# Dense pass: earlier x loads, GELU interleaved with the layer evacuations, and the final normalisation written straight to the store buffer

A Trainium2 kernel in raw Bass, reviewed for correctness before it was run.

## The reference

~~~python
import numpy as np
import jax
import jax.numpy as jnp
def _softmax(x, axis=-1):
    return jax.nn.softmax(x, axis=axis)
def _gelu(x):
    return jax.nn.gelu(x, approximate=True)
def _silu(x):
    return jax.nn.silu(x)
def _sigmoid(x):
    return jax.nn.sigmoid(x)
def _layernorm(x, axis=-1, eps=1e-05):
    m = jnp.mean(x, axis=axis, keepdims=True)
    v = jnp.var(x, axis=axis, keepdims=True)
    return (x - m) / jnp.sqrt(v + eps)
def _scatter_add(tgt, idx, src, axis=0):
    return tgt.at[idx].add(src)
def _segment_sum(src, seg, n):
    return jax.ops.segment_sum(src, seg, n)
kernel_name = 'mk_gnn_resnorm_d4_gnn_r64_679e37'
def setup_inputs(seed: int=0):
    np.random.seed(seed)
    _w = jnp.asarray
    def _rec_inputs():
        import jax
        import jax.numpy as jnp
        _gk = jax.random.key(seed)
        x = -8.776e-05 + 1 * jax.random.normal(jax.random.fold_in(_gk, 1), (20000, 256), jnp.float32)
        src = jax.random.randint(jax.random.fold_in(_gk, 2), (5000,), 0, 20000, jnp.int32)
        dst = jnp.minimum((20000 * jax.random.uniform(jax.random.fold_in(_gk, 3), (5000,)) ** 2.0).astype(jnp.int32), 19999)
        _o = jnp.argsort(dst, stable=True)
        src = src[_o]
        dst = dst[_o]
        edge_attr_64 = 0.000189758 + 1.00013 * jax.random.normal(jax.random.fold_in(_gk, 11), (5000, 64), jnp.float32)
        return (x, src, dst, edge_attr_64)
    x, src, dst, edge_attr_64 = _rec_inputs()
    def _L0_gnn_setup():
        import jax, jax.numpy as jnp
        import numpy as np
        N = 20000
        E = 5000
        IN = 256
        H = 4
        C = 64
        D = H * C
        LN_EPS = 1e-05
        key = jax.random.key(seed)
        ks = jax.random.split(key, 8)
        w = lambda k, sh: jax.random.normal(k, sh, jnp.float32) * 0.05
        return {'x': jax.random.normal(ks[0], (N, IN), jnp.float32), 'edge_index': jax.random.randint(ks[1], (2, E), 0, N, dtype=jnp.int32), 'Wq': w(ks[2], (IN, D)), 'bq': jnp.zeros((D,), jnp.float32), 'Wk': w(ks[3], (IN, D)), 'bk': jnp.zeros((D,), jnp.float32), 'Wv': w(ks[4], (IN, D)), 'bv': jnp.zeros((D,), jnp.float32), 'Wskip': w(ks[5], (IN, D)), 'bskip': jnp.zeros((D,), jnp.float32), 'gamma': jnp.ones((D,), jnp.float32), 'beta_ln': jnp.zeros((D,), jnp.float32)}
    _L0_gnn_all = _L0_gnn_setup()
    _L0_gnn_in = {k: v for k, v in _L0_gnn_all.items() if k in ('Wq', 'bq', 'Wk', 'bk', 'Wv', 'bv', 'Wskip', 'bskip', 'gamma', 'beta_ln')}
    del _L0_gnn_all
    def _L1_gnn_setup():
        import jax, jax.numpy as jnp
        import numpy as np
        N, E = (50000, 12500)
        HID, EDIM, HEADS = (256, 64, 8)
        C = HID // HEADS
        NEG_SLOPE = 0.2
        LN_EPS = 1e-05
        def _gat_block(x, edge_index, edge_attr, W, W_e, att_src, att_dst, att_edge, bias, gamma, beta):
            n = x.shape[0]
            src, dst = (edge_index[0], edge_index[1])
            xp = (x @ W).reshape(n, HEADS, C)
            a_src = jnp.einsum('nhc,hc->nh', xp, att_src)
            a_dst = jnp.einsum('nhc,hc->nh', xp, att_dst)
            ep = (edge_attr @ W_e).reshape(-1, HEADS, C)
            a_edge = jnp.einsum('ehc,hc->eh', ep, att_edge)
            alpha = a_src[src] + a_dst[dst] + a_edge
            alpha = jax.nn.leaky_relu(alpha, NEG_SLOPE)
            m = jax.ops.segment_max(alpha, dst, num_segments=n)
            m = jnp.where(jnp.isfinite(m), m, 0.0)
            ea = jnp.exp(alpha - m[dst])
            den = jax.ops.segment_sum(ea, dst, num_segments=n)
            attn = ea / (den[dst] + 1e-16)
            msg = xp[src] * attn[:, :, None]
            out = jax.ops.segment_sum(msg, dst, num_segments=n)
            h = out.reshape(n, HEADS * C) + bias
            y = x + h
            mu = jnp.mean(y, axis=-1, keepdims=True)
            var = jnp.var(y, axis=-1, keepdims=True)
            return (y - mu) * jax.lax.rsqrt(var + LN_EPS) * gamma + beta
        key = jax.random.key(seed)
        ks = jax.random.split(key, 12)
        s = 1.0 / np.sqrt(HID)
        se = 1.0 / np.sqrt(EDIM)
        return {'x': jax.random.normal(ks[0], (N, HID), jnp.float32), 'edge_index': jax.random.randint(ks[1], (2, E), 0, N, jnp.int32), 'edge_attr': jax.random.normal(ks[2], (E, EDIM), jnp.float32), 'W': jax.random.uniform(ks[3], (HID, HEADS * C), jnp.float32, -s, s), 'W_e': jax.random.uniform(ks[4], (EDIM, HEADS * C), jnp.float32, -se, se), 'att_src': jax.random.normal(ks[5], (HEADS, C), jnp.float32) * 0.1, 'att_dst': jax.random.normal(ks[6], (HEADS, C), jnp.float32) * 0.1, 'att_edge': jax.random.normal(ks[7], (HEADS, C), jnp.float32) * 0.1, 'bias': jnp.zeros((HEADS * C,), jnp.float32), 'gamma': jnp.ones((HID,), jnp.float32), 'beta': jnp.zeros((HID,), jnp.float32)}
    _L1_gnn_all = _L1_gnn_setup()
    _L1_gnn_in = {k: v for k, v in _L1_gnn_all.items() if k in ('W', 'W_e', 'att_src', 'att_dst', 'att_edge', 'bias', 'gamma', 'beta')}
    del _L1_gnn_all
    def _L2_gnn_setup():
        import jax, jax.numpy as jnp
        import numpy as np
        N_NODES = 50000
        N_EDGES = 12500
        IN_CH = 256
        HID_CH = 256
        OUT_CH = 256
        N_LAYERS = 3
        key = jax.random.key(seed)
        ks = jax.random.split(key, 8)
        s_in = 1.0 / np.sqrt(IN_CH)
        s_h = 1.0 / np.sqrt(HID_CH)
        return {'x': jax.random.normal(ks[0], (N_NODES, IN_CH), dtype=jnp.float32), 'W_in': jax.random.normal(ks[1], (IN_CH, HID_CH), dtype=jnp.float32) * s_in, 'b_in': jnp.zeros((HID_CH,), dtype=jnp.float32), 'W_agg': jax.random.normal(ks[2], (N_LAYERS, HID_CH, HID_CH), dtype=jnp.float32) * s_h, 'W_self': jax.random.normal(ks[3], (N_LAYERS, HID_CH, HID_CH), dtype=jnp.float32) * s_h, 'b_hid': jnp.zeros((N_LAYERS, HID_CH), dtype=jnp.float32), 'W_out': jax.random.normal(ks[4], (HID_CH, OUT_CH), dtype=jnp.float32) * s_h, 'b_out': jnp.zeros((OUT_CH,), dtype=jnp.float32), 'edge_index': jax.random.randint(ks[5], (2, N_EDGES), 0, N_NODES, dtype=jnp.int64)}
    _L2_gnn_all = _L2_gnn_setup()
    _L2_gnn_in = {k: v for k, v in _L2_gnn_all.items() if k in ('W_in', 'b_in', 'W_agg', 'W_self', 'b_hid', 'W_out', 'b_out')}
    del _L2_gnn_all
    def _L3_gnn_setup():
        import jax, jax.numpy as jnp
        import numpy as np
        N_NODES = 50000
        def _gcn_layer(h_in, W, b, src, dst, norm_edge, n_nodes):
            h = h_in @ W
            msg = h[src] * norm_edge[:, None]
            agg = jax.ops.segment_sum(msg, dst, num_segments=n_nodes)
            return agg + b
        key = jax.random.key(seed)
        ks = jax.random.split(key, 8)
        n, c_in, c_out = (N_NODES, 256, 256)
        hid = 2 * c_out
        E = 12500
        x = jax.random.normal(ks[0], (n, c_in), dtype=jnp.float32)
        edge_index = jax.random.randint(ks[1], (2, E), 0, n, dtype=jnp.int64)
        def glorot(k, fan_in, fan_out):
            s = jnp.sqrt(6.0 / (fan_in + fan_out)).astype(jnp.float32)
            return jax.random.uniform(k, (fan_in, fan_out), jnp.float32, -s, s)
        return {'x': x, 'edge_index': edge_index, 'W1': glorot(ks[2], c_in, hid), 'b1': jnp.zeros((hid,), jnp.float32), 'W2': glorot(ks[3], hid, hid), 'b2': jnp.zeros((hid,), jnp.float32), 'W3': glorot(ks[4], hid, c_out), 'b3': jnp.zeros((c_out,), jnp.float32)}
    _L3_gnn_all = _L3_gnn_setup()
    _L3_gnn_in = {k: v for k, v in _L3_gnn_all.items() if k in ('W1', 'b1', 'W2', 'b2', 'W3', 'b3')}
    del _L3_gnn_all
    return {'x': x, 'src': src, 'dst': dst, 'edge_attr_64': edge_attr_64, 'L0_gnn_Wq': _L0_gnn_in['Wq'], 'L0_gnn_bq': _L0_gnn_in['bq'], 'L0_gnn_Wk': _L0_gnn_in['Wk'], 'L0_gnn_bk': _L0_gnn_in['bk'], 'L0_gnn_Wv': _L0_gnn_in['Wv'], 'L0_gnn_bv': _L0_gnn_in['bv'], 'L0_gnn_Wskip': _L0_gnn_in['Wskip'], 'L0_gnn_bskip': _L0_gnn_in['bskip'], 'L0_gnn_gamma': _L0_gnn_in['gamma'], 'L0_gnn_beta_ln': _L0_gnn_in['beta_ln'], 'L1_gnn_W': _L1_gnn_in['W'], 'L1_gnn_W_e': _L1_gnn_in['W_e'], 'L1_gnn_att_src': _L1_gnn_in['att_src'], 'L1_gnn_att_dst': _L1_gnn_in['att_dst'], 'L1_gnn_att_edge': _L1_gnn_in['att_edge'], 'L1_gnn_bias': _L1_gnn_in['bias'], 'L1_gnn_gamma': _L1_gnn_in['gamma'], 'L1_gnn_beta': _L1_gnn_in['beta'], 'L2_gnn_W_in': _L2_gnn_in['W_in'], 'L2_gnn_b_in': _L2_gnn_in['b_in'], 'L2_gnn_W_agg': _L2_gnn_in['W_agg'], 'L2_gnn_W_self': _L2_gnn_in['W_self'], 'L2_gnn_b_hid': _L2_gnn_in['b_hid'], 'L2_gnn_W_out': _L2_gnn_in['W_out'], 'L2_gnn_b_out': _L2_gnn_in['b_out'], 'L3_gnn_W1': _L3_gnn_in['W1'], 'L3_gnn_b1': _L3_gnn_in['b1'], 'L3_gnn_W2': _L3_gnn_in['W2'], 'L3_gnn_b2': _L3_gnn_in['b2'], 'L3_gnn_W3': _L3_gnn_in['W3'], 'L3_gnn_b3': _L3_gnn_in['b3']}
def reference(x, src, dst, edge_attr_64, L0_gnn_Wq, L0_gnn_bq, L0_gnn_Wk, L0_gnn_bk, L0_gnn_Wv, L0_gnn_bv, L0_gnn_Wskip, L0_gnn_bskip, L0_gnn_gamma, L0_gnn_beta_ln, L1_gnn_W, L1_gnn_W_e, L1_gnn_att_src, L1_gnn_att_dst, L1_gnn_att_edge, L1_gnn_bias, L1_gnn_gamma, L1_gnn_beta, L2_gnn_W_in, L2_gnn_b_in, L2_gnn_W_agg, L2_gnn_W_self, L2_gnn_b_hid, L2_gnn_W_out, L2_gnn_b_out, L3_gnn_W1, L3_gnn_b1, L3_gnn_W2, L3_gnn_b2, L3_gnn_W3, L3_gnn_b3):
    import jax
    import jax.numpy as jnp
    def _L0_gnn_ref(x, edge_index, Wq, bq, Wk, bk, Wv, bv, Wskip, bskip, gamma, beta_ln):
        import jax, jax.numpy as jnp
        import numpy as np
        N = 20000
        E = 5000
        IN = 256
        H = 4
        C = 64
        D = H * C
        LN_EPS = 1e-05
        src = edge_index[0]
        dst = edge_index[1]
        q = (x @ Wq + bq).reshape(N, H, C)
        k = (x @ Wk + bk).reshape(N, H, C)
        v = (x @ Wv + bv).reshape(N, H, C)
        scale = 1.0 / jnp.sqrt(jnp.float32(C))
        alpha = jnp.einsum('ehc,ehc->eh', q[dst], k[src]) * scale
        m = jax.ops.segment_max(alpha, dst, num_segments=N)
        m = jnp.where(jnp.isfinite(m), m, 0.0)
        a = jnp.exp(alpha - m[dst])
        denom = jax.ops.segment_sum(a, dst, num_segments=N)
        a = a / (denom[dst] + 1e-16)
        msg = a[:, :, None] * v[src]
        agg = jax.ops.segment_sum(msg, dst, num_segments=N)
        out = agg.reshape(N, D) + (x @ Wskip + bskip)
        out = jax.nn.gelu(out, approximate=False)
        mu = jnp.mean(out, axis=-1, keepdims=True)
        var = jnp.var(out, axis=-1, keepdims=True)
        out = (out - mu) * jax.lax.rsqrt(var + LN_EPS) * gamma + beta_ln
        return out
    def _L1_gnn_ref(x, edge_index, edge_attr, W, W_e, att_src, att_dst, att_edge, bias, gamma, beta):
        import jax, jax.numpy as jnp
        import numpy as np
        N, E = (50000, 12500)
        HID, EDIM, HEADS = (256, 64, 8)
        C = HID // HEADS
        NEG_SLOPE = 0.2
        LN_EPS = 1e-05
        def _gat_block(x, edge_index, edge_attr, W, W_e, att_src, att_dst, att_edge, bias, gamma, beta):
            n = x.shape[0]
            src, dst = (edge_index[0], edge_index[1])
            xp = (x @ W).reshape(n, HEADS, C)
            a_src = jnp.einsum('nhc,hc->nh', xp, att_src)
            a_dst = jnp.einsum('nhc,hc->nh', xp, att_dst)
            ep = (edge_attr @ W_e).reshape(-1, HEADS, C)
            a_edge = jnp.einsum('ehc,hc->eh', ep, att_edge)
            alpha = a_src[src] + a_dst[dst] + a_edge
            alpha = jax.nn.leaky_relu(alpha, NEG_SLOPE)
            m = jax.ops.segment_max(alpha, dst, num_segments=n)
            m = jnp.where(jnp.isfinite(m), m, 0.0)
            ea = jnp.exp(alpha - m[dst])
            den = jax.ops.segment_sum(ea, dst, num_segments=n)
            attn = ea / (den[dst] + 1e-16)
            msg = xp[src] * attn[:, :, None]
            out = jax.ops.segment_sum(msg, dst, num_segments=n)
            h = out.reshape(n, HEADS * C) + bias
            y = x + h
            mu = jnp.mean(y, axis=-1, keepdims=True)
            var = jnp.var(y, axis=-1, keepdims=True)
            return (y - mu) * jax.lax.rsqrt(var + LN_EPS) * gamma + beta
        return _gat_block(x, edge_index, edge_attr, W, W_e, att_src, att_dst, att_edge, bias, gamma, beta)
    def _L2_gnn_ref(x, W_in, b_in, W_agg, W_self, b_hid, W_out, b_out, edge_index):
        import jax, jax.numpy as jnp
        import numpy as np
        N_NODES = 50000
        N_EDGES = 12500
        IN_CH = 256
        HID_CH = 256
        OUT_CH = 256
        N_LAYERS = 3
        n = x.shape[0]
        dst = edge_index[0]
        src = edge_index[1]
        n_layers = W_agg.shape[0]
        h = x @ W_in + b_in
        deg = jax.ops.segment_sum(jnp.ones_like(dst, dtype=h.dtype), dst, num_segments=n)
        deg = jnp.maximum(deg, 1.0)[:, None]
        for l in range(n_layers):
            agg = jax.ops.segment_sum(h[src], dst, num_segments=n) / deg
            h = jax.nn.relu(agg @ W_agg[l] + h @ W_self[l] + b_hid[l])
        return h @ W_out + b_out
    def _L3_gnn_ref(x, edge_index, W1, b1, W2, b2, W3, b3):
        import jax, jax.numpy as jnp
        import numpy as np
        N_NODES = 50000
        def _gcn_layer(h_in, W, b, src, dst, norm_edge, n_nodes):
            h = h_in @ W
            msg = h[src] * norm_edge[:, None]
            agg = jax.ops.segment_sum(msg, dst, num_segments=n_nodes)
            return agg + b
        n = x.shape[0]
        loops = jnp.arange(n, dtype=edge_index.dtype)
        src = jnp.concatenate([edge_index[0], loops])
        dst = jnp.concatenate([edge_index[1], loops])
        deg = jax.ops.segment_sum(jnp.ones_like(dst, dtype=x.dtype), dst, num_segments=n)
        dinv = jnp.where(deg > 0, jax.lax.rsqrt(deg), 0.0)
        norm_edge = dinv[src] * dinv[dst]
        h = x
        for W, b in ((W1, b1), (W2, b2), (W3, b3)):
            h = jax.nn.relu(_gcn_layer(h, W, b, src, dst, norm_edge, n))
        return h
    edge_index = jnp.stack([src, dst])
    x = _layernorm(x + _L0_gnn_ref(x, edge_index, L0_gnn_Wq, L0_gnn_bq, L0_gnn_Wk, L0_gnn_bk, L0_gnn_Wv, L0_gnn_bv, L0_gnn_Wskip, L0_gnn_bskip, L0_gnn_gamma, L0_gnn_beta_ln), axis=-1)
    x = _layernorm(x + _L1_gnn_ref(x, edge_index, edge_attr_64, L1_gnn_W, L1_gnn_W_e, L1_gnn_att_src, L1_gnn_att_dst, L1_gnn_att_edge, L1_gnn_bias, L1_gnn_gamma, L1_gnn_beta), axis=-1)
    x = _layernorm(x + _L2_gnn_ref(x, L2_gnn_W_in, L2_gnn_b_in, L2_gnn_W_agg, L2_gnn_W_self, L2_gnn_b_hid, L2_gnn_W_out, L2_gnn_b_out, edge_index), axis=-1)
    x = _layernorm(x + _L3_gnn_ref(x, edge_index, L3_gnn_W1, L3_gnn_b1, L3_gnn_W2, L3_gnn_b2, L3_gnn_W3, L3_gnn_b3), axis=-1)
    return x
_drawn_inputs = setup_inputs
def setup_inputs(seed=0):
    import zlib
    import numpy as np
    out = dict(_drawn_inputs(seed))
    spreads = {'L0_gnn_bq': (0.0, 0.8),
     'L0_gnn_bk': (0.0, 2.0),
     'L0_gnn_bv': (0.0, 0.1),
     'L0_gnn_bskip': (0.0, 0.1),
     'L0_gnn_gamma': (1.0, 0.2),
     'L0_gnn_beta_ln': (0.0, 0.1),
     'L1_gnn_bias': (0.0, 0.1),
     'L1_gnn_gamma': (1.0, 0.2),
     'L1_gnn_beta': (0.0, 0.1),
     'L2_gnn_b_in': (0.0, 0.1),
     'L2_gnn_b_hid': (0.0, 0.1),
     'L2_gnn_b_out': (0.0, 0.1),
     'L3_gnn_b1': (0.0, 0.1),
     'L3_gnn_b2': (0.0, 0.1),
     'L3_gnn_b3': (0.0, 0.1)}
    factors = {'edge_attr_64': 8.0,
     'L1_gnn_W_e': 8.0,
     'L1_gnn_att_src': 200.0,
     'L1_gnn_att_dst': 200.0,
     'L1_gnn_att_edge': 8.0}
    for name, (base, spread) in spreads.items():
        noise = np.random.default_rng([zlib.crc32(name.encode()), seed]).standard_normal(out[name].shape)
        drawn = base * np.exp(spread * noise) if base else spread * noise
        out[name] = jnp.asarray(drawn.astype(out[name].dtype))
    for name, factor in factors.items():
        out[name] = (out[name] * factor).astype(out[name].dtype)
    return out
~~~

## The kernel before

This version passed the check below.

Parts that the change does not touch are left out, as marked.

~~~python
from contextlib import ExitStack
import concourse.bass as bass
from concourse import mybir
F32 = mybir.dt.float32
I32 = mybir.dt.int32
U32 = mybir.dt.uint32
BF16 = mybir.dt.bfloat16
ALU = mybir.AluOpType
ACT = mybir.ActivationFunctionType
AX = mybir.AxisListType
P = 128
R = 125
J = 4
C = R * J
D = 256
DB = D // P
EPS = 1e-5
BIG = 1e30
def rows_of(table, n):
    return table[bass.ds(n * C, C), :].rearrange("(j p) d -> p j d", p=R)
def wide(row, j=J):
    return row.unsqueeze(1).broadcast_to([row.shape[0], j, row.shape[1]])
def wait(e, s, value):
    e.wait_ge(s, value)
    e.nop(nofuse=True)
def transposes(e, K, out, rows, blocks, width=P):
    for k in range(blocks):
# ... lines 28 to 30 left out
    return last
def product_T(e, out, w, m, xT, blocks, first=True, last=True):
    for k in range(blocks):
        mm = e.matmul(out, w[:, k, m * P:(m + 1) * P], xT[:, k, :],
                      start=first and k == 0, stop=last and k == blocks - 1)
    return mm
def product_rows(e, out, w, xT, blocks, aggT=None, ident=None):
    for j in range(J):
# ... lines 39 to 42 left out
        else:
            for m in range(DB):
                half = out[0:R, j, m * P:(m + 1) * P]
                for k in range(blocks):
                    e.matmul(half, xT[:, k, j * R:(j + 1) * R], w[:, k, m * P:(m + 1) * P],
                             start=k == 0, stop=False)
                mm = e.matmul(half, aggT[:, m, j * R:(j + 1) * R], ident[:, :], start=False, stop=True)
    return mm
def agg_rows(e, out, aggT, ident):
# ... lines 52 to 54 left out
    return mm
def ln_stats(e, L, t, src):
    for j in range(J):
        ins = e.bn_stats(L["stats"][:, j, :], src[:, j, :])
# ... lines 59 to 62 left out
    ins.then_inc(L["s_var"], 1)
def ln_scale(e, L, t, src, dst):
    e.wait_ge(L["s_rstd"], t)
    for j in range(J):
# ... lines 67 to 69 left out
def ln_affine(e, L, t, src, gamma, plus, dst):
# ... lines 71 to 79 left out
    return ins
def ln_vector(e, K, L, t, src, dst):
    ln_stats(e, L, t, src)
    return ln_scale(e, L, t, src, dst)
def ln_pool(e, K, L, t):
    wait(e, L["s_var"], t)
# ... lines 86 to 94 left out
def scopes(nc, ctx, name):
    def sb(n, s, d=F32):
        return ctx.enter_context(nc.sbuf_tensor(f"{name}_{n}", s, d))
    def ps(n, s, d=F32):
        return ctx.enter_context(nc.psum_tensor(f"{name}_{n}", s, d))
    sems = []
    def sem(n):
        sems.append(nc.alloc_semaphore(name=f"{name}_{n}"))
        return sems[-1]
    def done():
        if sems:
            nc.clear_and_free_semaphores(sems)
            nc.all_engine_barrier()
    ctx.callback(done)
    return sb, ps, sem
def load_constants(nc, K, A):
    mats = {"Wq": A["L0_gnn_Wq"], "Wk": A["L0_gnn_Wk"], "Wv": A["L0_gnn_Wv"], "Wskip": A["L0_gnn_Wskip"],
            "W": A["L1_gnn_W"], "W_in": A["L2_gnn_W_in"], "W_out": A["L2_gnn_W_out"],
            "W1": A["L3_gnn_W1"], "W2": A["L3_gnn_W2"], "W3": A["L3_gnn_W3"]}
    for l in range(3):
        mats[f"Wagg{l}"] = A["L2_gnn_W_agg"][l]
        mats[f"Wself{l}"] = A["L2_gnn_W_self"][l]
    cols = {"bq": A["L0_gnn_bq"], "bk": A["L0_gnn_bk"], "bv": A["L0_gnn_bv"], "b_in": A["L2_gnn_b_in"],
            "b1": A["L3_gnn_b1"], "b2": A["L3_gnn_b2"]}
    for l in range(3):
        cols[f"b_hid{l}"] = A["L2_gnn_b_hid"][l]
    rows = {"bskip": A["L0_gnn_bskip"], "gamma0": A["L0_gnn_gamma"], "beta0": A["L0_gnn_beta_ln"],
            "bias1": A["L1_gnn_bias"], "gamma1": A["L1_gnn_gamma"], "beta1": A["L1_gnn_beta"],
            "b_out": A["L2_gnn_b_out"], "b3": A["L3_gnn_b3"]}
    sb = K["sb"]
    for n, m in mats.items():
        K[n] = sb(n, [P, m.shape[0] // P, m.shape[1]])
    for n, m in cols.items():
        K[n] = sb(n, [P, m.shape[0] // P])
    for n, m in rows.items():
        K[n] = sb(n, [R, m.shape[0]])
    K["ident"] = sb("ident", [P, P])
    K["mhalf"] = sb("mhalf", [R, J])
    with ExitStack() as ctx:
        sem = scopes(nc, ctx, "const")[2]
        s_w, s_i0, s_i1 = sem("s_w"), sem("s_i0"), sem("s_i1")
        block = ctx.enter_context(nc.Block())
        @block.sync
        def _(e):
            for n, m in mats.items():
                e.dma_start(K[n][:, :, :], m.rearrange("(k p) n -> p k n", p=P)).then_inc(s_w, 16)
            for n, m in cols.items():
                e.dma_start(K[n][:, :], m.rearrange("(k p) -> p k", p=P),
                            allow_slow_non_contiguous=True).then_inc(s_w, 16)
            for n, m in rows.items():
                e.dma_start(K[n][:, :], m.unsqueeze(0).broadcast_to([R, m.shape[0]])).then_inc(s_w, 16)
            e.wait_ge(s_w, 16 * (len(mats) + len(cols) + len(rows)))
        @block.gpsimd
        def _(e):
            e.memset(K["mhalf"][:, :], -0.5)
            e.memset(K["ident"][:, :], 0.0).then_inc(s_i0, 1)
            e.wait_ge(s_i0, 1)
            e.affine_select(out=K["ident"][:, :], in_=K["ident"][:, :], compare_op=ALU.not_equal, fill=1.0,
                            base=0, pattern=[[-1, P]], channel_multiplier=1).then_inc(s_i1, 1)
def dense(nc, K, A, N):
    chunks = N // C
    RING = 2
    with ExitStack() as ctx:
        sb, ps, sem = scopes(nc, ctx, "dense")
        xr, xb, u = sb("xr", [R, J, D]), sb("xb", [R, J, D]), sb("u", [R, J, D])
        v = sb("v", [R, J, D])
        x1, x2, x3 = sb("x1", [R, J, D]), sb("x2", [R, J, D]), sb("x3", [R, J, D])
        t3, o, z = sb("t3", [R, J, D]), sb("o", [R, J, D]), sb("z", [R, J, D])
        xT, x2T, x3T = sb("xT", [P, DB, C]), sb("x2T", [P, DB, C]), sb("x3T", [P, DB, C])
        h = [sb(f"h{i}", [P, DB, C]) for i in range(2)]
        g1, g2 = sb("g1", [P, 2 * DB, C]), sb("g2", [P, 2 * DB, C])
        pF = ps("pF", [P, DB, 512])
        pG = ps("pG", [P, J, D])
        pO = ps("pO", [P, J, D])
        ring = ps("ring", [P, RING, 512])
        LF, LB = ln_buffers(sb, sem, "front"), ln_buffers(sb, sem, "back")
        s_x, s_xT, s_xTc, s_skip = sem("s_x"), sem("s_xT"), sem("s_xTc"), sem("s_skip")
        s_u, s_g, s_xb0, s_t0 = sem("s_u"), sem("s_g"), sem("s_xb0"), sem("s_t0")
        s_x1, s_y, s_xb1, s_t1 = sem("s_x1"), sem("s_y"), sem("s_xb1"), sem("s_t1")
        s_x2, s_x2T, s_x2Tc = sem("s_x2"), sem("s_x2T"), sem("s_x2Tc")
        s_mm, s_ev = sem("s_mm"), sem("s_ev")
        s_o, s_oa, s_ob, s_x3, s_x3T, s_x3Tc = (sem("s_o"), sem("s_oa"), sem("s_ob"), sem("s_x3"),
                                                sem("s_x3T"), sem("s_x3Tc"))
        s_z, s_za, s_zr, s_zb, s_out, s_st = (sem("s_z"), sem("s_za"), sem("s_zr"), sem("s_zb"),
                                              sem("s_out"), sem("s_st"))
        s_out0 = sem("s_out0")
        groups = [(K["W_in"], x2T, DB, m, K["b_in"], h[0], False) for m in range(DB)]
        for l in range(3):
            groups += [(K[f"Wself{l}"], h[l % 2], DB, m, K[f"b_hid{l}"], h[(l + 1) % 2], True)
                       for m in range(DB)]
        hL = h[1]
        G2 = len(groups)
        groups += [(K["W1"], x3T, DB, m, K["b1"], g1, True) for m in range(2 * DB)]
        groups += [(K["W2"], g1, 2 * DB, m, K["b2"], g2, True) for m in range(2 * DB)]
        G = len(groups)
        block = ctx.enter_context(nc.Block())
        @block.sync
        def _(e):
            e.dma_start(xr[:], rows_of(A["x"], 0)).then_inc(s_x, 16)
            with e.Fori(0, chunks - 1) as c:
                wait(e, s_t0, c + 1)
                e.dma_start(xr[:], rows_of(A["x"], c + 1)).then_inc(s_x, 16)
                wait(e, s_out, c + 1)
                e.dma_start(rows_of(A["out"], c), o[:]).then_inc(s_st, 16)
            e.wait_ge(s_out, chunks)
            e.dma_start(rows_of(A["out"], chunks - 1), o[:]).then_inc(s_st, 16)
            e.wait_ge(s_st, 16 * chunks + 1)
        def pe_front_x(e, c):
            wait(e, s_x, 16 * c + 16)
            transposes(e, K, pF, xr, DB).then_inc(s_xT, 1)
        def pe_front_skip(e, c):
            wait(e, s_xTc, c + 1)
            product_rows(e, pG, K["Wskip"], xT, DB).then_inc(s_skip, 1)
        def pe_front_x2(e, c):
            wait(e, s_x2, c + 1)
            transposes(e, K, pF, x2, DB).then_inc(s_x2T, 1)
        def pe_group(e, c, g):
            w, xin, nb, m, _, _, _ = groups[g]
            first_of_layer = g == 0 or groups[g - 1][1] is not xin
            wait(e, s_ev, c * G + (RING + g if first_of_layer else g + 1))
            product_T(e, ring[:, g % RING, 0:C], w, m, xin, nb).then_inc(s_mm, 1)
        def pe_back_1(e, c):
            wait(e, s_x2Tc, c + 1)
            for g in range(G2):
                pe_group(e, c, g)
            wait(e, s_ev, c * G + G2 + RING)
            product_rows(e, pO, K["W_out"], hL, DB).then_inc(s_o, 1)
        def pe_back_2(e, c):
            wait(e, s_x3, c + 1)
            transposes(e, K, pF, x3, DB).then_inc(s_x3T, 1)
            wait(e, s_x3Tc, c + 1)
            for g in range(G2, G):
                pe_group(e, c, g)
            wait(e, s_ev, c * G + G + RING)
            product_rows(e, pO, K["W3"], g2, 2 * DB).then_inc(s_z, 1)
        @block.tensor
        def _(e):
            pe_front_x(e, 0)
            pe_front_skip(e, 0)
            pe_front_x2(e, 0)
            with e.Fori(0, chunks - 1) as c:
                e.wait_ge(s_x2Tc, c + 1)
                pe_front_x(e, c + 1)
                pe_front_skip(e, c + 1)
                pe_back_1(e, c)
                pe_back_2(e, c)
                pe_front_x2(e, c + 1)
            pe_back_1(e, chunks - 1)
            pe_back_2(e, chunks - 1)
        def act_evac(e, c, g):
            _, _, _, m, bias, out, relu = groups[g]
            e.wait_ge(s_mm, c * G + g + 1)
            e.activation(out[:, m, :], ring[:, g % RING, 0:C], ACT.Relu if relu else ACT.Identity,
                         bias=bias[:, m:m + 1]).then_inc(s_ev, 1)
        def act_front_x(e, c):
            e.wait_ge(s_xT, c + 1)
            e.activation(xT[:, :, :], pF[:, :, 0:C], ACT.Copy).then_inc(s_xTc, 1)
        def act_gelu(e, c):
            e.wait_ge(s_u, c + 1)
            e.activation(v[:, :, :], u[:, :, :], ACT.Gelu).then_inc(s_g, 1)
        def act_front_x2(e, c):
            e.wait_ge(s_x2T, c + 1)
            e.activation(x2T[:, :, :], pF[:, :, 0:C], ACT.Copy).then_inc(s_x2Tc, 1)
        @block.scalar
        def _(e):
            e.sem_inc(s_ev, RING)
            act_front_x(e, 0)
            act_gelu(e, 0)
            act_front_x2(e, 0)
            def act_back_1(c):
                for g in range(G2):
                    act_evac(e, c, g)
            def act_back_2(c):
                e.wait_ge(s_x3T, c + 1)
                e.activation(x3T[:, :, :], pF[:, :, 0:C], ACT.Copy).then_inc(s_x3Tc, 1)
                for g in range(G2, G):
                    act_evac(e, c, g)
            def act_final(c):
                e.wait_ge(s_za, c + 1)
                e.activation(z[:, :, :], z[:, :, :], ACT.Relu).then_inc(s_zr, 1)
            with e.Fori(0, chunks - 1) as c:
                act_front_x(e, c + 1)
                act_gelu(e, c + 1)
                act_back_1(c)
                act_back_2(c)
                act_final(c)
                act_front_x2(e, c + 1)
            act_back_1(chunks - 1)
            act_back_2(chunks - 1)
            act_final(chunks - 1)
        def dve_front_u(e, c):
            e.drain()
            e.wait_ge(s_skip, c + 1)
            e.tensor_tensor(u[:, :, :], pG[0:R, :, :], wide(K["bskip"][:, :]), ALU.add).then_inc(s_u, 1)
        def dve_front_1(e, c):
            e.wait_ge(s_g, c + 1)
            ln_stats(e, LF, 4 * c + 1, v)
            wait(e, s_xb0, c + 1)
            ln_affine(e, LF, 4 * c + 1, v, K["gamma0"], xb, u).then_inc(s_t0, 1)
            e.wait_ge(s_t0, c + 1)
            ln_vector(e, K, LF, 4 * c + 2, u, x1).then_inc(s_x1, 1)
        def dve_front_2(e, c):
            e.wait_ge(s_x1, c + 1)
            e.tensor_tensor(v[:, :, :], x1[:, :, :], wide(K["bias1"][:, :]), ALU.add).then_inc(s_y, 1)
            e.wait_ge(s_y, c + 1)
            ln_stats(e, LF, 4 * c + 3, v)
            wait(e, s_xb1, c + 1)
            ln_affine(e, LF, 4 * c + 3, v, K["gamma1"], xb, u).then_inc(s_t1, 1)
            e.wait_ge(s_t1, c + 1)
            ln_vector(e, K, LF, 4 * c + 4, u, x2).then_inc(s_x2, 1)
        def dve_back_1(e, c):
            e.drain()
            e.wait_ge(s_o, c + 1)
            e.tensor_tensor(t3[:, :, :], pO[0:R, :, :], wide(K["b_out"][:, :]), ALU.add).then_inc(s_oa, 1)
            e.wait_ge(s_oa, c + 1)
            e.tensor_tensor(t3[:, :, :], t3[:, :, :], x2[:, :, :], ALU.add).then_inc(s_ob, 1)
            e.wait_ge(s_ob, c + 1)
            ln_vector(e, K, LB, 2 * c + 1, t3, x3).then_inc(s_x3, 1)
        def dve_back_2(e, c):
            e.drain()
            e.wait_ge(s_z, c + 1)
            e.tensor_tensor(z[:, :, :], pO[0:R, :, :], wide(K["b3"][:, :]), ALU.add).then_inc(s_za, 1)
            e.wait_ge(s_zr, c + 1)
            e.tensor_tensor(t3[:, :, :], z[:, :, :], x3[:, :, :], ALU.add).then_inc(s_zb, 1)
            e.wait_ge(s_zb, c + 1)
            ln_vector(e, K, LB, 2 * c + 2, t3, z).then_inc(s_out0, 1)
        @block.vector
        def _(e):
            dve_front_u(e, 0)
            dve_front_1(e, 0)
            dve_front_2(e, 0)
            with e.Fori(0, chunks - 1) as c:
                dve_front_u(e, c + 1)
                dve_front_1(e, c + 1)
                dve_back_1(e, c)
                dve_front_2(e, c + 1)
                dve_back_2(e, c)
            dve_back_1(e, chunks - 1)
            dve_back_2(e, chunks - 1)
        @block.gpsimd
        def _(e):
            e.sem_inc(s_st, 1)
            def pool_front_1(c):
                e.drain()
                e.wait_ge(s_x, 16 * c + 16)
                e.tensor_tensor(xb[:, :, :], xr[:, :, :], wide(K["beta0"][:, :]), ALU.add).then_inc(s_xb0, 1)
                ln_pool(e, K, LF, 4 * c + 1)
                ln_pool(e, K, LF, 4 * c + 2)
            def pool_front_2(c):
                e.wait_ge(s_x1, c + 1)
                e.tensor_tensor(xb[:, :, :], x1[:, :, :], wide(K["beta1"][:, :]), ALU.add).then_inc(s_xb1, 1)
                ln_pool(e, K, LF, 4 * c + 3)
                ln_pool(e, K, LF, 4 * c + 4)
            def pool_out(c):
                e.wait_ge(s_out0, c + 1)
                wait(e, s_st, 16 * c + 1)
                e.tensor_copy(o[:, :, :], z[:, :, :]).then_inc(s_out, 1)
            pool_front_1(0)
            pool_front_2(0)
            with e.Fori(0, chunks - 1) as c:
                pool_front_1(c + 1)
                ln_pool(e, K, LB, 2 * c + 1)
                pool_front_2(c + 1)
                ln_pool(e, K, LB, 2 * c + 2)
                pool_out(c)
            ln_pool(e, K, LB, 2 * (chunks - 1) + 1)
            ln_pool(e, K, LB, 2 * (chunks - 1) + 2)
            pool_out(chunks - 1)
TILES = 40
U = 8
FAR = 1 << 17
def column_loop(e, K, body):
    with e.Fori(0, TILES // U) as i:
        body(i)
def rank_edges(nc, K, A, name, key, table):
    E = key.shape[0]
    with ExitStack() as ctx:
        sb, ps, sem = scopes(nc, ctx, name)
        keyI, keyF = sb("keyI", [R, E], I32), sb("keyF", [R, E])
        count, before = sb("count", [R, 2 * E]), sb("before", [R, 2 * E], BF16)
        less = sb("less", [R, E], BF16)
        srcC, dstC, keyC = sb("srcC", [R, TILES], I32), sb("dstC", [R, TILES], I32), sb("keyC", [R, TILES])
        rank, rankU = sb("rank", [R, TILES]), sb("rankU", [R, TILES], U32)
        pay = sb("pay", [R, TILES, 4], I32)
        idx8, pay8 = sb("idx8", [R, U], U32), sb("pay8", [R, U, 4], I32)
        s_ld, s_count, s_pos, s_rank, s_c8, s_sc = (sem("s_ld"), sem("s_count"), sem("s_pos"),
                                                    sem("s_rank"), sem("s_c8"), sem("s_sc"))
        block = ctx.enter_context(nc.Block())
        @block.sync
        def _(e):
            e.dma_start(keyI[:], key.unsqueeze(0).broadcast_to([R, E])).then_inc(s_ld, 16)
            for c, a in ((srcC, A["src"]), (dstC, A["dst"])):
                e.dma_start(c[:], a.rearrange("(t p) -> p t", p=R), allow_slow_non_contiguous=True)\
                    .then_inc(s_ld, 16)
        @block.vector
        def _(e):
            e.wait_ge(s_ld, 48)
            e.tensor_copy(keyF[:], keyI[:])
            e.tensor_copy(keyC[:], (srcC if key is A["src"] else dstC)[:])
            e.wait_ge(s_pos, 1)
            e.tensor_copy(pay[:, :, 0], srcC[:])
            e.tensor_copy(pay[:, :, 1], dstC[:])
            e.wait_ge(s_count, 1)
            e.tensor_scalar(before[:], count[:], float(E), 0.5, ALU.is_lt, ALU.mult)
            e.drain()
            with e.Fori(0, TILES) as t:
                e.scalar_tensor_tensor(out=less[:], in0=keyF[:], scalar=keyC[:, bass.ds(t, 1)],
                                       in1=before[:, bass.ds(t * (-R) + E, E)], op0=ALU.subtract,
                                       op1=ALU.is_lt, accum_out=rank[:, bass.ds(t, 1)])
                e.drain()
            e.tensor_copy(rankU[:], rank[:]).then_inc(s_rank, 1)
        @block.gpsimd
        def _(e):
            e.memset(pay[:], 0)
            e.drain()
            e.iota(pay[:, :, 2], pattern=[[R, TILES]], base=0, channel_multiplier=1).then_inc(s_pos, 1)
            e.iota(count[:], pattern=[[1, 2 * E]], base=0, channel_multiplier=-1,
                   allow_small_or_imprecise_dtypes=True).then_inc(s_count, 1)
            e.wait_ge(s_rank, 1)
            def body(i):
                e.tensor_copy(idx8[:], rankU[:, bass.ds(i * U, U)])
                e.tensor_copy(pay8[:], pay[:, bass.ds(i * U, U), :]).then_inc(s_c8, 1)
                wait(e, s_c8, i + 1)
                for k in range(U):
                    e.indirect_dma_start(table, bass.IndirectOffsetOnAxis(ap=idx8[:, k:k + 1], axis=0),
                                         pay8[:, k, :], None).then_inc(s_sc, 16)
                wait(e, s_sc, i * (16 * U) + 16 * U)
            column_loop(e, K, body)
def load_sorted(nc, K, A, S):
    with ExitStack() as ctx:
        sb, ps, sem = scopes(nc, ctx, "sorted")
        rows = [sb(f"rows{i}", [R, TILES, 4], I32) for i in range(2)]
        keyT = [sb(f"keyT{i}", [TILES, R]) for i in range(2)]
        pk = ps("pk", [P, 2, 512])
        zero = sb("zero", [R, 4 * K["N"] // R])
        s_ld, s_col, s_T, s_Tc, s_st, s_z, s_ord = (sem("s_ld"), sem("s_col"), sem("s_T"), sem("s_Tc"),
                                                    sem("s_st"), sem("s_z"), sem("s_ord"))
        block = ctx.enter_context(nc.Block())
        @block.sync
        def _(e):
            for i in range(2):
                e.dma_start(rows[i][:], S["edges"][i].rearrange("(t p) w -> p t w", p=R)).then_inc(s_ld, 16)
            e.wait_ge(s_z, 1)
# ... lines 438 to 462 left out
def load_segments(nc, K, name, S, i, seg):
    E = K["E"]
# ... lines 465 to 479 left out
def node_maps(nc, K, A, S):
    E, N = K["E"], K["N"]
    with ExitStack() as ctx:
# ... lines 483 to 583 left out
        def _(e):
            e.wait_ge(s_one, 1)
            for i in range(2):
                e.wait_ge(s_cnt, i + 1)
                for t in range(TILES):
                    e.matmul(pc[0:R, 2 * i, t:t + 1], cnt[0:1, t * R:(t + 1) * R], one[0:1, 0:1],
                             start=True, stop=True)
                    mm = e.matmul(pc[0:R, 2 * i + 1, t:t + 1], seg[i][0:1, t * R + 1:(t + 1) * R + 1],
                                  one[0:1, 0:1], start=True, stop=True)
                mm.then_inc(s_c, 1)
        @block.gpsimd
        def _(e):
            e.iota(pos[:], pattern=[[R, TILES]], base=0, channel_multiplier=1,
                   allow_small_or_imprecise_dtypes=True).then_inc(s_pos, 1)
            e.wait_ge(s_at, 1)
            for i in range(2):
                def body(j):
# ... lines 601 to 604 left out
                    for k in range(U):
                        e.indirect_dma_start(S["nodes"], bass.IndirectOffsetOnAxis(ap=idx8[:, k:k + 1], axis=0),
                                             pay8[:, k, :], None, bounds_check=2 * N - 1,
                                             oob_is_err=False).then_inc(s_sc, 16)
                    wait(e, s_sc, turn * (16 * U) + 16 * U)
                column_loop(e, K, body)
# ... lines 611 to 754 left out
def scores1(nc, K, A, S, alpha, adst):
    with ExitStack() as ctx:
# ... lines 757 to 768 left out
        def _(e):
            with e.Fori(0, n_chunks) as n:
                e.sem_inc(s_go, 1)
                e.dma_start(ow[:], rows_of(S["X1"], n)).then_inc(s_lin, 16)
                wait(e, s_alc, n + 1)
                wait(e, s_vc, n + 1)
# ... lines 775 to 783 left out
        def _(e):
            with e.Fori(0, n_chunks) as n:
# ... lines 786 to 791 left out
                for k in range(DB):
                    e.matmul(p[3][0:8, 0, 0:C], K["WAs"][:, k, :], msT[:, k, :], start=k == 0, stop=False)
                e.matmul(p[3][0:8, 0, 0:C], K["WAe"][:, :], eaT[:, :], start=False, stop=True)
                for k in range(DB):
                    mm = e.matmul(p[3][0:8, 1, 0:C], K["WAd"][:, k, :], owT[:, k, :], start=k == 0, stop=k == DB - 1)
# ... lines 797 to 815 left out
def softmax(nc, K, name, H, seg, alpha, adst):
    E = K["E"]
# ... lines 818 to 859 left out
def layer0_rows(nc, K, A, S, seg, attn):
    with ExitStack() as ctx:
# ... lines 862 to 867 left out
        L = ln_buffers(sb, sem, "l0")
# ... lines 869 to 872 left out
        half = K["E"] // C
        parts = ((0, True), (half, False))
        @block.sync
        def _(e):
            for base, msg in parts:
                with e.Fori(base, base + half) as n:
# ... lines 879 to 881 left out
                    wait(e, s_x1, n + 1)
                    e.dma_start(rows_of(S["X1"], n), x1[:]).then_inc(s_st, 16)
                    wait(e, s_st, n * 16 + 16)
        @block.gpsimd
# ... lines 886 to 900 left out
        def _(e):
            for base, msg in parts:
                with e.Fori(base, base + half) as n:
                    if msg:
                        wait(e, s_go, n + 1)
                        for m in range(DB):
                            mm = e.matmul(pE[:, m, 0:C], K["rep0"][:, m * P:(m + 1) * P],
                                          attn[0:4, bass.ds(n * C, C)], start=True, stop=True)
                        mm.then_inc(s_ex, 1)
                    e.wait_ge(s_row, n * (16 * J) + 16 * J)
# ... lines 911 to 923 left out
        def _(e):
            e.memset(carry[:], 0.0)
            e.drain()
            for base, msg in parts:
                with e.Fori(base, base + half) as n:
# ... lines 929 to 936 left out
                    e.wait_ge(s_g, n + 1)
                    ln_vector(e, K, L, 2 * n + 1, v, u).then_inc(s_n, 1)
                    e.wait_ge(s_t, n + 1)
                    ln_vector(e, K, L, 2 * n + 2, u, x1).then_inc(s_x1, 1)
                    e.drain()
def layer1_rows(nc, K, A, S, seg, attn):
    with ExitStack() as ctx:
# ... lines 944 to 949 left out
        L = ln_buffers(sb, sem, "l1")
# ... lines 951 to 955 left out
        half = K["E"] // C
        parts = ((0, True), (half, False))
        @block.sync
        def _(e):
            e.dma_start(b_in[:], A["L2_gnn_b_in"].unsqueeze(0).broadcast_to([R, D])).then_inc(s_b, 16)
            for base, msg in parts:
                with e.Fori(base, base + half) as n:
                    e.dma_start(x1[:], rows_of(S["X1"], n)).then_inc(s_lin, 16)
                    if msg:
                        e.dma_start(vT[:], S["V"][bass.ds(n, 1)].rearrange("o p k c -> p (o k) c")).then_inc(s_v, 16)
                    wait(e, s_x2, n + 1)
                    e.dma_start(rows_of(S["X2"], n), x2[:]).then_inc(s_st, 16)
                    wait(e, s_hc, n + 1)
                    e.dma_start(rows_of(S["H"][0], n), h[:]).then_inc(s_st, 16)
                    wait(e, s_st, n * 32 + 32)
        @block.gpsimd
# ... lines 972 to 985 left out
        def _(e):
            for base, msg in parts:
                with e.Fori(base, base + half) as n:
                    if msg:
                        wait(e, s_lin, n * 16 + 16)
                        for m in range(DB):
                            mm = e.matmul(pE[:, m, 0:C], K["rep1"][:, m * P:(m + 1) * P],
                                          attn[0:8, bass.ds(n * C, C)], start=True, stop=True)
                        mm.then_inc(s_ex, 1)
                        e.wait_ge(s_ag, n + 1)
# ... lines 996 to 1006 left out
        def _(e):
# ... lines 1008 to 1010 left out
            for base, msg in parts:
                with e.Fori(base, base + half) as n:
# ... lines 1013 to 1022 left out
                    else:
                        wait(e, s_y, n + 1)
                    ln_vector(e, K, L, 2 * n + 1, u, v).then_inc(s_n, 1)
                    e.wait_ge(s_t, n + 1)
                    ln_vector(e, K, L, 2 * n + 2, v, x2).then_inc(s_x2, 1)
                    e.wait_ge(s_h, n + 1)
                    e.tensor_tensor(h[:], pR[0:R, :, :], wide(b_in[:, :]), ALU.add).then_inc(s_hc, 1)
                    e.drain()
def layer2_rows(nc, K, A, S, seg, l):
    tail = l == 2
    with ExitStack() as ctx:
# ... lines 1034 to 1041 left out
        L = ln_buffers(sb, sem, "l2")
# ... lines 1043 to 1046 left out
        half = K["E"] // C
        parts = ((0, False), (half, True))
        Wself, Wagg = K[f"Wself{l}"], K[f"Wagg{l}"]
        s_ownG, s_x2G = sem("s_ownG"), sem("s_x2G")
        @block.sync
        def _(e):
            e.dma_start(bias[:], A["L2_gnn_b_hid"][l].unsqueeze(0).broadcast_to([R, D])).then_inc(s_b, 16)
            for base, msg in parts:
                with e.Fori(base, base + half) as n:
                    e.sem_inc(s_go, 1)
                    if not (msg and l == 0):
                        e.dma_start(ow[:], rows_of(S["H"][l], n)).then_inc(s_own, 16)
                    if tail and not msg:
                        e.dma_start(x2[:], rows_of(S["X2"], n)).then_inc(s_x2, 16)
                    if tail:
                        wait(e, s_x3, n + 1)
                        e.dma_start(rows_of(S["X3"], n), x3[:]).then_inc(s_st, 16)
                    else:
                        wait(e, s_h, n + 1)
                        e.dma_start(rows_of(S["H"][l + 1], n), h[:]).then_inc(s_st, 16)
                    wait(e, s_st, n * 16 + 16)
        @block.gpsimd
# ... lines 1069 to 1088 left out
        def _(e):
            for base, msg in parts:
                with e.Fori(base, base + half) as n:
                    rows_there(e, n, base, msg and l == 0, s_own, s_ownG)
                    transposes(e, K, pT, ow, DB).then_inc(s_T, 1)
                    if msg:
# ... lines 1095 to 1098 left out
                    for j in range(J):
                        terms = [(owT, Wself)] + ([(agg, Wagg)] if msg else [])
                        for a, (xT, w) in enumerate(terms):
                            for k in range(DB):
                                mm = e.matmul(pR[0:R, j, :], xT[:, k, j * R:(j + 1) * R], w[:, k, :],
                                              start=a == 0 and k == 0, stop=a == len(terms) - 1 and k == DB - 1)
                    mm.then_inc(s_r, 1)
                    if tail:
# ... lines 1107 to 1121 left out
        def _(e):
# ... lines 1123 to 1125 left out
            for base, msg in parts:
                with e.Fori(base, base + half) as n:
# ... lines 1128 to 1135 left out
                    if tail:
# ... lines 1137 to 1141 left out
                        e.drain()
                        ln_vector(e, K, L, n + 1, u, x3).then_inc(s_x3, 1)
                    e.drain()
def layer3_rows(nc, K, A, S, seg, l):
    with ExitStack() as ctx:
# ... lines 1147 to 1162 left out
        L = ln_buffers(sb, sem, "l3")
        s_b, s_go, s_idx, s_own, s_x3, s_msg, s_w, s_T, s_M, s_ag, s_tT, s_r, s_b1, s_g, s_gT, s_gTc, s_z, s_zc, s_st, s_out = (
            sem(n) for n in ("s_b", "s_go", "s_idx", "s_own", "s_x3", "s_msg", "s_w", "s_T", "s_M", "s_ag",
                             "s_tT", "s_r", "s_b1", "s_g", "s_gT", "s_gTc", "s_z", "s_zc", "s_st", "s_out"))
        block = ctx.enter_context(nc.Block())
        half = K["E"] // C
        parts = ((0, True), (half, False))
        src = [S["X3"], S["G"], S["Z"]][l]
        vec = [A["L3_gnn_b1"], A["L3_gnn_b2"], A["L3_gnn_b3"]][l]
        G = 16 * J
        s_ownG, s_x3G, s_sc = sem("s_ownG"), sem("s_x3G"), sem("s_sc")
        loaded_before = half if l == 0 else 0
        def own_there(e, n, msg):
            if l == 0 and msg:
                wait(e, s_ownG, n * G + G)
            else:
# ... lines 1179 to 1185 left out
        def _(e):
            e.dma_start(bias[:], vec.unsqueeze(0).broadcast_to([R, vec.shape[0]])).then_inc(s_b, 16)
            for base, msg in parts:
                with e.Fori(base, base + half) as n:
                    e.sem_inc(s_go, 1)
                    if not (msg and l == 0):
                        e.dma_start(ow[:], rows_of(src, n)).then_inc(s_own, 16)
                    if l == 2 and not msg:
                        e.dma_start(x3[:], rows_of(S["X3"], n)).then_inc(s_x3, 16)
                    if l == 0:
                        wait(e, s_g, n + 1)
                        e.dma_start(rows_of(S["G"], n), g[:]).then_inc(s_st, 16)
                        wait(e, s_st, n * 16 + 16)
                    elif l == 1:
                        wait(e, s_zc, n + 1)
                        e.dma_start(rows_of(S["Z"], n), z[:]).then_inc(s_st, 16)
                        wait(e, s_st, n * 16 + 16)
                    else:
                        wait(e, s_sc, n * G + G)
        @block.gpsimd
        def _(e):
            for base, msg in parts:
                with e.Fori(base, base + half) as n:
                    wait(e, s_go, n + 1)
                    if l < 2 and msg:
                        g_ = 1 + (l == 0)
                        gather(e, src, K["m2s"] if l == 0 else K["m1s"], idxb[0], ms, n, s_idx, n * g_ + 1, s_msg)
                        if l == 0:
                            gather(e, src, K["ownA"], idxb[1], ow, n, s_idx, n * g_ + 2, s_ownG)
                    if l == 2:
# ... lines 1216 to 1223 left out
                        ln_pool(e, K, L, n + 1)
                        wait(e, s_out, n + 1)
                        for j in range(J):
                            e.indirect_dma_start(A["out"], bass.IndirectOffsetOnAxis(ap=idxb[2][:, j:j + 1], axis=0),
                                                 z[:, j, :], None, bounds_check=K["N"] - 1, oob_is_err=False)\
                                .then_inc(s_sc, 16)
        @block.tensor
# ... lines 1231 to 1268 left out
        def _(e):
# ... lines 1270 to 1272 left out
            for base, msg in parts:
                with e.Fori(base, base + half) as n:
# ... lines 1275 to 1293 left out
                    else:
# ... lines 1295 to 1304 left out
                        e.drain()
                        ln_vector(e, K, L, n + 1, u, z).then_inc(s_out, 1)
                    e.drain()
def build(nc, A):
    K = {}
    N, _ = A["x"].shape
    E = A["src"].shape[0]
    K["N"], K["E"] = N, E
    def scratch(name, shape, d=F32):
        return nc.dram_tensor(name, shape, d, kind="Internal").ap()
    S = dict(
# ... lines 1316 to 1318 left out
        V=scratch("V", [E // C, P, DB, C]),
        X1=scratch("X1", [2 * E, D]), X2=scratch("X2", [2 * E, D]), X3=scratch("X3", [2 * E, D]),
        H=[scratch(f"H{i}", [2 * E, D]) for i in range(3)],
        G=scratch("G", [2 * E, 2 * D]), Z=scratch("Z", [2 * E, D]))
# ... lines 1323 to 1363 left out
_INS = ['x', 'src', 'dst', 'edge_attr_64', 'L0_gnn_Wq', 'L0_gnn_bq', 'L0_gnn_Wk', 'L0_gnn_bk', 'L0_gnn_Wv',
# ... lines 1365 to 1369 left out
def kernel(**inputs):
# ... lines 1371 to 1373 left out
    from concourse.bass_utils import run_bass_kernel_spmd as _run
    nc = _bacc.Bacc("TRN2", target_bir_lowering=False, num_devices=1)
    arrays, args = {}, {}
    for name in _INS:
        a = _np.ascontiguousarray(inputs[name])
        arrays[f"in_{name}_dram"] = a
        args[name] = nc.dram_tensor(f"in_{name}_dram", a.shape, _mybir.dt.from_np(a.dtype), kind="ExternalInput").ap()
    out_shape = inputs['x'].shape
    args["out"] = nc.dram_tensor("out_0_dram", out_shape, _mybir.dt.float32, kind="ExternalOutput").ap()
# ... lines 1383 to 1386 left out
~~~

## The change

The dense pass is shortened by removing serial waits between chunks. The sync queue loads each x chunk as soon as the previous one has been consumed, without first waiting to store an older output chunk. ScalarE runs the next chunk's GELU between layer evacuations, so the PE's first groups do not wait for it. VectorE writes the last layer norm directly into `o`, which removes GpSimd's copy and the semaphore `s_out0`.

~~~diff
--- before.py
+++ after.py
@@ -176,9 +176,8 @@
         s_o, s_oa, s_ob, s_x3, s_x3T, s_x3Tc = (sem("s_o"), sem("s_oa"), sem("s_ob"), sem("s_x3"),
                                                 sem("s_x3T"), sem("s_x3Tc"))
         s_z, s_za, s_zr, s_zb, s_out, s_st = (sem("s_z"), sem("s_za"), sem("s_zr"), sem("s_zb"),
                                               sem("s_out"), sem("s_st"))
-        s_out0 = sem("s_out0")
         groups = [(K["W_in"], x2T, DB, m, K["b_in"], h[0], False) for m in range(DB)]
         for l in range(3):
             groups += [(K[f"Wself{l}"], h[l % 2], DB, m, K[f"b_hid{l}"], h[(l + 1) % 2], True)
                        for m in range(DB)]
@@ -190,15 +189,18 @@
         block = ctx.enter_context(nc.Block())
         @block.sync
         def _(e):
             e.dma_start(xr[:], rows_of(A["x"], 0)).then_inc(s_x, 16)
-            with e.Fori(0, chunks - 1) as c:
-                wait(e, s_t0, c + 1)
-                e.dma_start(xr[:], rows_of(A["x"], c + 1)).then_inc(s_x, 16)
+            e.wait_ge(s_t0, 1)
+            e.dma_start(xr[:], rows_of(A["x"], 1)).then_inc(s_x, 16)
+            with e.Fori(0, chunks - 2) as c:
+                wait(e, s_t0, c + 2)
+                e.dma_start(xr[:], rows_of(A["x"], c + 2)).then_inc(s_x, 16)
                 wait(e, s_out, c + 1)
                 e.dma_start(rows_of(A["out"], c), o[:]).then_inc(s_st, 16)
-            e.wait_ge(s_out, chunks)
-            e.dma_start(rows_of(A["out"], chunks - 1), o[:]).then_inc(s_st, 16)
+            for c in (chunks - 2, chunks - 1):
+                e.wait_ge(s_out, c + 1)
+                e.dma_start(rows_of(A["out"], c), o[:]).then_inc(s_st, 16)
             e.wait_ge(s_st, 16 * chunks + 1)
         def pe_front_x(e, c):
             wait(e, s_x, 16 * c + 16)
             transposes(e, K, pF, xr, DB).then_inc(s_xT, 1)
@@ -260,11 +262,13 @@
             e.sem_inc(s_ev, RING)
             act_front_x(e, 0)
             act_gelu(e, 0)
             act_front_x2(e, 0)
-            def act_back_1(c):
+            def act_back_1(c, gelu=False):
                 for g in range(G2):
                     act_evac(e, c, g)
+                    if gelu and g == G2 // 2:
+                        act_gelu(e, c + 1)
             def act_back_2(c):
                 e.wait_ge(s_x3T, c + 1)
                 e.activation(x3T[:, :, :], pF[:, :, 0:C], ACT.Copy).then_inc(s_x3Tc, 1)
                 for g in range(G2, G):
@@ -273,10 +277,9 @@
                 e.wait_ge(s_za, c + 1)
                 e.activation(z[:, :, :], z[:, :, :], ACT.Relu).then_inc(s_zr, 1)
             with e.Fori(0, chunks - 1) as c:
                 act_front_x(e, c + 1)
-                act_gelu(e, c + 1)
-                act_back_1(c)
+                act_back_1(c, gelu=True)
                 act_back_2(c)
                 act_final(c)
                 act_front_x2(e, c + 1)
             act_back_1(chunks - 1)
@@ -316,9 +319,11 @@
             e.tensor_tensor(z[:, :, :], pO[0:R, :, :], wide(K["b3"][:, :]), ALU.add).then_inc(s_za, 1)
             e.wait_ge(s_zr, c + 1)
             e.tensor_tensor(t3[:, :, :], z[:, :, :], x3[:, :, :], ALU.add).then_inc(s_zb, 1)
             e.wait_ge(s_zb, c + 1)
-            ln_vector(e, K, LB, 2 * c + 2, t3, z).then_inc(s_out0, 1)
+            ln_stats(e, LB, 2 * c + 2, t3)
+            wait(e, s_st, 16 * c + 1)
+            ln_scale(e, LB, 2 * c + 2, t3, o).then_inc(s_out, 1)
         @block.vector
         def _(e):
             dve_front_u(e, 0)
             dve_front_1(e, 0)
@@ -344,23 +349,17 @@
                 e.wait_ge(s_x1, c + 1)
                 e.tensor_tensor(xb[:, :, :], x1[:, :, :], wide(K["beta1"][:, :]), ALU.add).then_inc(s_xb1, 1)
                 ln_pool(e, K, LF, 4 * c + 3)
                 ln_pool(e, K, LF, 4 * c + 4)
-            def pool_out(c):
-                e.wait_ge(s_out0, c + 1)
-                wait(e, s_st, 16 * c + 1)
-                e.tensor_copy(o[:, :, :], z[:, :, :]).then_inc(s_out, 1)
             pool_front_1(0)
             pool_front_2(0)
             with e.Fori(0, chunks - 1) as c:
                 pool_front_1(c + 1)
                 ln_pool(e, K, LB, 2 * c + 1)
                 pool_front_2(c + 1)
                 ln_pool(e, K, LB, 2 * c + 2)
-                pool_out(c)
             ln_pool(e, K, LB, 2 * (chunks - 1) + 1)
             ln_pool(e, K, LB, 2 * (chunks - 1) + 2)
-            pool_out(chunks - 1)
 TILES = 40
 U = 8
 FAR = 1 << 17
 def column_loop(e, K, body):
~~~

## The check

The check is the build for the chip, then a run in the instruction-level simulator with its race detector on. The run must end, and the outputs must be finite and agree with the reference within bounds. The ways it can end:

A. it passes
B. a data race: two accesses to the same memory (SBUF, PSUM or DRAM) that nothing orders, a PSUM bank conflict among them
C. a semaphore race: a wait that different increments can meet, or an increment or clear that is not ordered with a wait and can change what the wait sees
D. deadlock or hang: instructions wait on each other for ever, whether the build finds the cycle, the simulator stops, or the run times out
E. NaN or inf turns up in an output or on the way
F. wrong values: finite, but they differ from the reference by more than the check allows
G. a read of memory that was never written or still holds another tile's data, or an access out of bounds
H. the build refuses the kernel: no space, an operand or instruction that the hardware rules do not allow, or a check of the builder such as low-precision accumulation
I. the chip stops the program with an error

## The review, before the run

N is 20000 and C is 500, so `chunks` is 40.

**Load schedule.** The prologue loads chunks 0 and 1. The loop runs c = 0..37 and loads c + 2, so chunks 2..39: 40 loads in all, none out of range. Stores are 0..37 in the loop, then 38 and 39. The closing `e.wait_ge(s_st, 16 * chunks + 1)` matches 40 stores plus GpSimd's `e.sem_inc(s_st, 1)`, which is still there.

**`xr` reuse.** Chunk k+1 overwrites `xr` after `s_t0 >= k+1`. That increment is on the `ln_affine` that follows `wait(e, s_xb0, c + 1)`, so GpSimd's read is finished. It also follows `s_g`, `s_u`, `s_skip`, `s_xTc` and `s_xT`, so the PE transposes are finished. The old loop relied on the same chain; its extra `s_out` wait protected nothing in `xr`.

**`o`, the place that deserves the least trust.** The writer is now VectorE and the reader is the store DMA.
- Before chunk c is written, `wait(e, s_st, 16 * c + 1)` needs all c earlier stores to be complete. Store c cannot issue until `s_out >= c+1`, so the threshold cannot be filled by a later store. The DMA page of the Trainium skill warns about overlapping DMAs on one semaphore; here only one store is in flight.
- At c = 0 only GpSimd's +1 can satisfy the wait.
- `s_out` rides on the last of the four `ln_scale` instructions. `layer0_rows` uses the same form for `x1` before its DMA.
- `ln_stats` increments `s_var` before the new wait, so GpSimd is not held up by it.

**Deadlock.**
- Sync trip c waits for `s_t0 >= c+2`. VectorE produces it in `dve_front_1(c+1)`, ahead of `dve_back_2(c)` in the same trip. It needs x(c+1), loaded one trip earlier.
- `dve_back_2(c)` needs store c-1, issued in sync trip c-1 after `s_out >= c`. There is no cycle. The last two chunks follow the same order in the sync epilogue.
- GELU for c+1 sits after evacuation g = 4 (G2 = 8). It waits for `s_u >= c+2`, which needs `pe_front_skip(c+1)`; the PE issues that before `pe_back_1(c)`. While ScalarE waits, the PE stalls at most on a ring slot, and VectorE's `dve_front_u(c+1)` needs nothing from groups 5 to 7.
- GpSimd's order (LF, LF, LB, LF, LF, LB) still matches VectorE's.

**GELU buffers.** `v` was last read in `dve_front_2(c)`, and the drain opening `dve_front_u(c+1)` precedes `s_u`. `u` is rewritten only after `s_g`. Every chunk still gets one GELU: chunk 0 in the prologue, 1..39 in the loop, and the epilogue calls `act_back_1` without one.

**Ordering that `pool_out` might have supplied.**
- `xb` for c+2 is written after GpSimd's `ln_pool(LF, 4(c+1)+4)`. Its `s_var` comes after VectorE's last read of `xb`.
- Adjacent LB calls in GpSimd's epilogue are separated by `s_rstd`, then VectorE, then `s_var`.
- `z` is no longer read by GpSimd. Its remaining accesses are ordered by `s_za`, `s_zr` and `s_zb`.

**PSUM.** `pF`, `pG`, `pO` and `ring` take two banks each, eight in all. The PSUM page's bank × quadrant collision rule is respected.
- `pO` is rewritten in `pe_back_1(c+1)` only after `s_ev` counts that follow `act_final(c)`, which waited for `s_za`.
- `pG` is rewritten only after `s_x2Tc`, downstream of VectorE's read.

**Semaphore thresholds.** `s_x`, `s_t0`, `s_out` and `s_u` each get their next increment only after the current waiters pass. No reference to `s_out0` remains in the shown code.

**Build and numerics.** No shape, dtype or capacity grows. Different trip counts per engine already occur in `rank_edges`. `ln_scale` returns its instruction, as `ln_vector` already relied on. The arithmetic is unchanged, and `o` is fully written before each store.

Chances: A 93, B 2, C 1, D 2, E 0.3, F 0.7, G 0.3, H 0.5, I 0.2.
Forecast: A

## The result

The version passed the check.

## Which parts matter

Each of these was run through the same check:

- the change without its part at lines 194 to 200 (from `with e.Fori(0, chunks - 1) as c:`) of the kernel before: passed the check

## Why

With N = 20000 and `C = R * J` = 500, `chunks` is 40. The version passed, and so did the variant that keeps the old sync loop with the rest of the change. The new load order is therefore not needed for correctness, and the other edits hold with either order.

**`o`: writer moved from GpSimd to VectorE.**
- Two waits order the buffer. VectorE runs `wait(e, s_st, 16 * c + 1)` before `ln_scale(e, LB, 2 * c + 2, t3, o).then_inc(s_out, 1)`, and sync waits for `s_out` at c + 1 before store c.
- Before store c is issued, `s_st` can hold at most 16c + 1: c finished stores plus GpSimd's `e.sem_inc(s_st, 1)`. The threshold is that maximum, so no partial count meets it.
- Without the `s_st` wait, VectorE could overwrite `o` while a store still reads it (not run).
- Had the seed gone out together with `pool_out`, VectorE at c = 0 would wait for `s_st >= 1`. Sync would wait for `s_out >= 1` before the first store, and neither could move (not run).

**Load schedule.**
- Loads cover chunk 0, chunk 1 and c + 2 for c = 0..37, which is 40 loads. Stores cover 0..37, 38 and 39, and `e.wait_ge(s_st, 16 * chunks + 1)` asks for 641.
- Sync trip c waits for `s_t0 >= c + 2`, which needs chunk c + 1 in `xr`. The second prologue load or the previous trip has issued it.
- Without that prologue load, trip 0 would wait for a result of chunk 1 that nobody had loaded (not run).
- `s_t0` comes after `s_g`, `s_u`, `s_skip`, `s_xTc`, `s_xT` and `s_xb0`, so both readers of `xr` are finished before it is overwritten.

**GELU in the middle of `act_back_1`.**
- G2 is 2 + 3 · 2 = 8, so GELU for chunk c + 1 follows evacuation 4.
- It needs `s_u`, which comes from `dve_front_u(e, c + 1)`, first in VectorE's trip. That needs `pe_front_skip(e, c + 1)`, which PE issues before `pe_back_1(e, c)`, and `act_front_x(e, c + 1)`, first in ScalarE's trip.
- PE can still run group 5. Group 6 starts a layer and waits for evacuation 5, which only delays PE.
- The latest safe place is before `act_back_2(c)`. VectorE runs `dve_front_1(e, c + 1)`, which waits for `s_g`, ahead of `dve_back_1(e, c)`, which produces `s_x3`. ScalarE's `act_back_2` first waits for `s_x3T`, which PE gives only after `s_x3`. GELU placed after that wait would close a cycle (not run).
- `v` is free because its last readers belong to `dve_front_2(c)`, ahead of the drain and the add that raises `s_u`.

**`pool_out` removed.**
- `xb` is still protected: GpSimd's next write follows `ln_pool(e, K, LF, 4 * c + 4)`, whose `s_var` comes after VectorE's last read of `xb`.
- `z` now has only VectorE and ScalarE as users, ordered by `s_za` and `s_zr`.

**Not settled.** The GELU move and the direct write into `o` were not run apart from each other. The bodies of `ln_scale` and `ln_pool` are partly left out. Neither run shows whether the kernel became faster.

## On a chip

Nothing shown was run on a chip, so timing and any gain from the reordering stay open. `s_out` is raised only by the instruction that `ln_scale` returns, so the store relies on the earlier writes of that call having landed too. The Trainium skill's "VectorE: DVE Perf Modes" warns that the drain after each op does not by itself make a result visible to the next one, and no chip run above tests this form.

## The review in hindsight

The forecast was right. The deciding step was the trace of `o`: that "Store c cannot issue until `s_out >= c+1`, so the threshold cannot be filled by a later store", together with noticing that GpSimd's `e.sem_inc(s_st, 1)` is still there to satisfy the first wait.

The statement that the old loop's extra `s_out` wait "protected nothing in `xr`" agrees with the first run, in which each load comes one chunk earlier relative to that wait; old and new sync loops both pass.

The GELU paragraph reaches the right conclusion but stops early. The PE's stall at group 6 is on evacuation 5, the layer's input, not on a ring slot, which evacuation 4 has already freed. The paragraph shows that groups 5 to 7 are not needed for `s_u`, yet it does not give the real bound. VectorE waits for `s_g` before it reaches `dve_back_1(c)`, so GELU has to precede `act_back_2(c)`. The PSUM lines cover `pO` and `pG` but do not work out `pF`, which three transposes per chunk share. It is safe through `s_xTc`, `s_x3Tc` and `s_x2Tc`.

## What to carry to other kernels

When a buffer's writer moves to another engine, find the wait that frees the buffer, the increment that announces it, and any seeding increment, and count all three at trip 0 and at the last trip. When a load is moved one chunk ahead, check that prologue, index, threshold and trip count move together; here both the shifted and the unshifted loop passed because each was consistent. When an instruction moves within an in-order engine, look for the first later wait on that engine that depends on its result; the instruction must stay ahead of it.
